# Pacing of the first-choice row gathers on the GpSimd queue at the end of the feed-forward block

A Trainium2 kernel in raw Bass, reviewed for correctness before it was run.

## The reference

~~~python
import numpy as np
import jax
import jax.numpy as jnp
def _softmax(x, axis=-1):
    return jax.nn.softmax(x, axis=axis)
def _gelu(x):
    return jax.nn.gelu(x, approximate=True)
def _silu(x):
    return jax.nn.silu(x)
def _sigmoid(x):
    return jax.nn.sigmoid(x)
def _layernorm(x, axis=-1, eps=1e-05):
    m = jnp.mean(x, axis=axis, keepdims=True)
    v = jnp.var(x, axis=axis, keepdims=True)
    return (x - m) / jnp.sqrt(v + eps)
def _scatter_add(tgt, idx, src, axis=0):
    return tgt.at[idx].add(src)
def _segment_sum(src, seg, n):
    return jax.ops.segment_sum(src, seg, n)
kernel_name = 'mk_decoder_preln_d1_seqx_r4_b5a06d'
def setup_inputs(seed: int=0):
    np.random.seed(seed)
    _w = jnp.asarray
    def _rec_inputs():
        import jax
        import jax.numpy as jnp
        _rk = jax.random.key(seed)
        x = 7.22e-05 + 1 * jax.random.normal(jax.random.fold_in(_rk, 1), (8, 256, 512), jnp.float32)
        _lenS = 256 - jax.random.randint(jax.random.fold_in(_rk, 7), (8,), 0, max(1, 256 // 4) + 1, jnp.int32)
        _lenS2 = 256 - jax.random.randint(jax.random.fold_in(_rk, 8), (8,), 0, max(1, 256 // 4) + 1, jnp.int32)
        _ctx_1024P = jax.random.normal(jax.random.fold_in(_rk, 11), (8, 16, 256), jnp.float32)
        _ctx_1024c = jax.random.dirichlet(jax.random.fold_in(_rk, 511), 0.3 * jnp.ones((16,), jnp.float32), (8, 256))
        _ctx_1024t = jnp.einsum('bsk,bkd->bsd', _ctx_1024c, _ctx_1024P)
        _ctx_1024t = _ctx_1024t * jax.lax.rsqrt(jnp.mean(jnp.square(_ctx_1024t)) + 1e-12) * 0.953939
        ctx_1024 = -1.39393e-06 + 0.999914 * (_ctx_1024t + 0.3 * jax.random.normal(jax.random.fold_in(_rk, 611), (8, 256, 256), jnp.float32))
        fside_BxSx2_0 = jax.random.uniform(jax.random.fold_in(_rk, 12), (8, 256, 2), jnp.float32, 0.0, 0.999707)
        return (x, ctx_1024, fside_BxSx2_0)
    x, ctx_1024, fside_BxSx2_0 = _rec_inputs()
    def _L0_attn_setup():
        import jax, jax.numpy as jnp
        import numpy as np
        HIDDEN = 512
        HEAD_DIM = 64
        N_HEADS = HIDDEN // HEAD_DIM
        ROT_DIM = HEAD_DIM // 2
        THETA = 10000.0
        SCALE_BASE = 512.0
        EPS = 1e-05
        B, S = (1, 512)
        def _rotate_half(t):
            x1 = t[..., 0::2]
            x2 = t[..., 1::2]
            return jnp.stack([-x2, x1], axis=-1).reshape(t.shape)
        def _xpos_rotary(q, k, seqlen):
            dim = ROT_DIM
            inv_freq = 1.0 / THETA ** (jnp.arange(0, dim, 2, dtype=jnp.float32) / dim)
            t = jnp.arange(seqlen, dtype=jnp.float32)
            freqs = t[:, None] * inv_freq[None, :]
            freqs = jnp.repeat(freqs, 2, axis=-1)
            base_scale = (jnp.arange(0, dim, 2, dtype=jnp.float32) + 0.4 * dim) / (1.4 * dim)
            power = (t - seqlen // 2) / SCALE_BASE
            scale = base_scale[None, :] ** power[:, None]
            scale = jnp.concatenate([scale, scale], axis=-1)
            cos, sin = (jnp.cos(freqs), jnp.sin(freqs))
            def apply(x, sc):
                xr, xp = (x[..., :dim], x[..., dim:])
                xr = xr * cos * sc + _rotate_half(xr) * sin * sc
                return jnp.concatenate([xr, xp], axis=-1)
            return (apply(q, scale), apply(k, 1.0 / scale))
        def _msr_forward(x, wqkv, wg, wo, gn_weight, gn_bias):
            b, s, _ = x.shape
            qkv = x @ wqkv.T
            qkv = qkv.reshape(b, s, N_HEADS, 3 * HEAD_DIM).transpose(0, 2, 1, 3)
            q, k, v = jnp.split(qkv, 3, axis=-1)
            q, k = _xpos_rotary(q, k, s)
            gamma = 1.0 - 2.0 ** (-5.0 - jnp.arange(N_HEADS, dtype=jnp.float32))
            idx = jnp.arange(s)
            nm = idx[:, None] - idx[None, :]
            decay = jnp.where(nm >= 0, gamma[:, None, None] ** jnp.maximum(nm, 0).astype(jnp.float32), 0.0)
            scores = jnp.einsum('bhid,bhjd->bhij', q, k) * decay
            ret = jnp.einsum('bhij,bhjd->bhid', scores, v)
            mean = ret.mean(axis=(2, 3), keepdims=True)
            var = ret.var(axis=(2, 3), keepdims=True)
            ret = (ret - mean) / jnp.sqrt(var + EPS)
            ret = ret * gn_weight[None, :, None, None] + gn_bias[None, :, None, None]
            y = ret.transpose(0, 2, 1, 3).reshape(b, s, HIDDEN)
            g = x @ wg.T
            mish = g * jnp.tanh(jax.nn.softplus(g))
            return mish * y @ wo.T
        key = jax.random.key(seed)
        ks = jax.random.split(key, 4)
        std = HIDDEN ** (-0.5)
        x = jax.random.normal(ks[0], (B, S, HIDDEN), jnp.float32)
        wqkv = jax.random.normal(ks[1], (3 * HIDDEN, HIDDEN), jnp.float32) * std
        wg = jax.random.normal(ks[2], (HIDDEN, HIDDEN), jnp.float32) * std
        wo = jax.random.normal(ks[3], (HIDDEN, HIDDEN), jnp.float32) * std
        gn_weight = jnp.ones((N_HEADS,), jnp.float32)
        gn_bias = jnp.zeros((N_HEADS,), jnp.float32)
        return {'x': x, 'wqkv': wqkv, 'wg': wg, 'wo': wo, 'gn_weight': gn_weight, 'gn_bias': gn_bias}
    _L0_attn_all = _L0_attn_setup()
    _L0_attn_in = {k: v for k, v in _L0_attn_all.items() if k in ('wqkv', 'wg', 'wo', 'gn_weight', 'gn_bias')}
    del _L0_attn_all
    def _L0_xattn_setup():
        import jax, jax.numpy as jnp
        import numpy as np
        DIM = 512
        CTX_DIM = 256
        N_HEADS = 32
        HEAD_DIM = DIM // N_HEADS
        POS_DIM = 2
        B, N, CTXN = (2, 512, 512)
        ROPE_BASE = 10000.0
        def apply_axial_rope(x, pos):
            b, n, h, d = x.shape
            p = pos.shape[-1]
            dpa = d // p
            half = dpa // 2
            freqs = ROPE_BASE ** (-jnp.arange(half, dtype=x.dtype) / half)
            ang = pos[..., :, None] * freqs
            cos = jnp.cos(ang)[:, :, None, :, :]
            sin = jnp.sin(ang)[:, :, None, :, :]
            xr = x.reshape(b, n, h, p, half, 2)
            x1, x2 = (xr[..., 0], xr[..., 1])
            out = jnp.stack([x1 * cos - x2 * sin, x1 * sin + x2 * cos], axis=-1)
            return out.reshape(b, n, h, d)
        key = jax.random.key(seed)
        ks = jax.random.split(key, 8)
        x = jax.random.normal(ks[0], (B, N, DIM), jnp.float32)
        ctx = jax.random.normal(ks[1], (B, CTXN, CTX_DIM), jnp.float32)
        pos_map = jax.random.uniform(ks[2], (B, N, POS_DIM), jnp.float32)
        ctx_pos_map = jax.random.uniform(ks[3], (B, CTXN, POS_DIM), jnp.float32)
        Wq = jax.random.normal(ks[4], (DIM, DIM), jnp.float32) / np.sqrt(DIM)
        Wkv = jax.random.normal(ks[5], (CTX_DIM, 2 * DIM), jnp.float32) / np.sqrt(CTX_DIM)
        Wout = jax.random.normal(ks[6], (DIM, DIM), jnp.float32) / np.sqrt(DIM)
        bout = jnp.zeros((DIM,), jnp.float32)
        return {'x': x, 'ctx': ctx, 'pos_map': pos_map, 'ctx_pos_map': ctx_pos_map, 'Wq': Wq, 'Wkv': Wkv, 'Wout': Wout, 'bout': bout}
    _L0_xattn_all = _L0_xattn_setup()
    _L0_xattn_in = {k: v for k, v in _L0_xattn_all.items() if k in ('Wq', 'Wkv', 'Wout', 'bout')}
    del _L0_xattn_all
    def _L0_ffn_setup():
        import jax, jax.numpy as jnp
        import numpy as np
        B, T, C = (2, 256, 512)
        E, TOPK = (8, 2)
        F_MOE = 352
        F_SHARED = 1408
        key = jax.random.key(seed)
        ks = jax.random.split(key, 9)
        s = 0.02
        return {'x': jax.random.normal(ks[0], (B, T, C), dtype=jnp.float32), 'gate_w': jax.random.normal(ks[1], (E, C), dtype=jnp.float32) * s, 'expert_fc1': jax.random.normal(ks[2], (E, F_MOE, C), dtype=jnp.float32) * s, 'expert_fc2': jax.random.normal(ks[3], (E, F_MOE, C), dtype=jnp.float32) * s, 'expert_proj': jax.random.normal(ks[4], (E, C, F_MOE), dtype=jnp.float32) * s, 'shared_fc1': jax.random.normal(ks[5], (F_SHARED, C), dtype=jnp.float32) * s, 'shared_fc2': jax.random.normal(ks[6], (F_SHARED, C), dtype=jnp.float32) * s, 'shared_proj': jax.random.normal(ks[7], (C, F_SHARED), dtype=jnp.float32) * s, 'shared_gate_w': jax.random.normal(ks[8], (1, C), dtype=jnp.float32) * s}
    _L0_ffn_all = _L0_ffn_setup()
    _L0_ffn_in = {k: v for k, v in _L0_ffn_all.items() if k in ('gate_w', 'expert_fc1', 'expert_fc2', 'expert_proj', 'shared_fc1', 'shared_fc2', 'shared_proj', 'shared_gate_w')}
    del _L0_ffn_all
    return {'x': x, 'ctx_1024': ctx_1024, 'fside_BxSx2_0': fside_BxSx2_0, 'L0_attn_wqkv': _L0_attn_in['wqkv'], 'L0_attn_wg': _L0_attn_in['wg'], 'L0_attn_wo': _L0_attn_in['wo'], 'L0_attn_gn_weight': _L0_attn_in['gn_weight'], 'L0_attn_gn_bias': _L0_attn_in['gn_bias'], 'L0_xattn_Wq': _L0_xattn_in['Wq'], 'L0_xattn_Wkv': _L0_xattn_in['Wkv'], 'L0_xattn_Wout': _L0_xattn_in['Wout'], 'L0_xattn_bout': _L0_xattn_in['bout'], 'L0_ffn_gate_w': _L0_ffn_in['gate_w'], 'L0_ffn_expert_fc1': _L0_ffn_in['expert_fc1'], 'L0_ffn_expert_fc2': _L0_ffn_in['expert_fc2'], 'L0_ffn_expert_proj': _L0_ffn_in['expert_proj'], 'L0_ffn_shared_fc1': _L0_ffn_in['shared_fc1'], 'L0_ffn_shared_fc2': _L0_ffn_in['shared_fc2'], 'L0_ffn_shared_proj': _L0_ffn_in['shared_proj'], 'L0_ffn_shared_gate_w': _L0_ffn_in['shared_gate_w']}
def reference(x, ctx_1024, fside_BxSx2_0, L0_attn_wqkv, L0_attn_wg, L0_attn_wo, L0_attn_gn_weight, L0_attn_gn_bias, L0_xattn_Wq, L0_xattn_Wkv, L0_xattn_Wout, L0_xattn_bout, L0_ffn_gate_w, L0_ffn_expert_fc1, L0_ffn_expert_fc2, L0_ffn_expert_proj, L0_ffn_shared_fc1, L0_ffn_shared_fc2, L0_ffn_shared_proj, L0_ffn_shared_gate_w):
    import jax
    import jax.numpy as jnp
    def _L0_attn_ref(x, wqkv, wg, wo, gn_weight, gn_bias):
        import jax, jax.numpy as jnp
        import numpy as np
        HIDDEN = 512
        HEAD_DIM = 64
        N_HEADS = HIDDEN // HEAD_DIM
        ROT_DIM = HEAD_DIM // 2
        THETA = 10000.0
        SCALE_BASE = 512.0
        EPS = 1e-05
        B, S = (1, 512)
        def _rotate_half(t):
            x1 = t[..., 0::2]
            x2 = t[..., 1::2]
            return jnp.stack([-x2, x1], axis=-1).reshape(t.shape)
        def _xpos_rotary(q, k, seqlen):
            dim = ROT_DIM
            inv_freq = 1.0 / THETA ** (jnp.arange(0, dim, 2, dtype=jnp.float32) / dim)
            t = jnp.arange(seqlen, dtype=jnp.float32)
            freqs = t[:, None] * inv_freq[None, :]
            freqs = jnp.repeat(freqs, 2, axis=-1)
            base_scale = (jnp.arange(0, dim, 2, dtype=jnp.float32) + 0.4 * dim) / (1.4 * dim)
            power = (t - seqlen // 2) / SCALE_BASE
            scale = base_scale[None, :] ** power[:, None]
            scale = jnp.concatenate([scale, scale], axis=-1)
            cos, sin = (jnp.cos(freqs), jnp.sin(freqs))
            def apply(x, sc):
                xr, xp = (x[..., :dim], x[..., dim:])
                xr = xr * cos * sc + _rotate_half(xr) * sin * sc
                return jnp.concatenate([xr, xp], axis=-1)
            return (apply(q, scale), apply(k, 1.0 / scale))
        def _msr_forward(x, wqkv, wg, wo, gn_weight, gn_bias):
            b, s, _ = x.shape
            qkv = x @ wqkv.T
            qkv = qkv.reshape(b, s, N_HEADS, 3 * HEAD_DIM).transpose(0, 2, 1, 3)
            q, k, v = jnp.split(qkv, 3, axis=-1)
            q, k = _xpos_rotary(q, k, s)
            gamma = 1.0 - 2.0 ** (-5.0 - jnp.arange(N_HEADS, dtype=jnp.float32))
            idx = jnp.arange(s)
            nm = idx[:, None] - idx[None, :]
            decay = jnp.where(nm >= 0, gamma[:, None, None] ** jnp.maximum(nm, 0).astype(jnp.float32), 0.0)
            scores = jnp.einsum('bhid,bhjd->bhij', q, k) * decay
            ret = jnp.einsum('bhij,bhjd->bhid', scores, v)
            mean = ret.mean(axis=(2, 3), keepdims=True)
            var = ret.var(axis=(2, 3), keepdims=True)
            ret = (ret - mean) / jnp.sqrt(var + EPS)
            ret = ret * gn_weight[None, :, None, None] + gn_bias[None, :, None, None]
            y = ret.transpose(0, 2, 1, 3).reshape(b, s, HIDDEN)
            g = x @ wg.T
            mish = g * jnp.tanh(jax.nn.softplus(g))
            return mish * y @ wo.T
        return _msr_forward(x, wqkv, wg, wo, gn_weight, gn_bias)
    def _L0_xattn_ref(x, ctx, pos_map, ctx_pos_map, Wq, Wkv, Wout, bout):
        import jax, jax.numpy as jnp
        import numpy as np
        DIM = 512
        CTX_DIM = 256
        N_HEADS = 32
        HEAD_DIM = DIM // N_HEADS
        POS_DIM = 2
        B, N, CTXN = (2, 512, 512)
        ROPE_BASE = 10000.0
        def apply_axial_rope(x, pos):
            b, n, h, d = x.shape
            p = pos.shape[-1]
            dpa = d // p
            half = dpa // 2
            freqs = ROPE_BASE ** (-jnp.arange(half, dtype=x.dtype) / half)
            ang = pos[..., :, None] * freqs
            cos = jnp.cos(ang)[:, :, None, :, :]
            sin = jnp.sin(ang)[:, :, None, :, :]
            xr = x.reshape(b, n, h, p, half, 2)
            x1, x2 = (xr[..., 0], xr[..., 1])
            out = jnp.stack([x1 * cos - x2 * sin, x1 * sin + x2 * cos], axis=-1)
            return out.reshape(b, n, h, d)
        b, n, _ = x.shape
        ctx_n = ctx.shape[1]
        q = (x @ Wq).reshape(b, n, N_HEADS, HEAD_DIM)
        k, v = jnp.split(ctx @ Wkv, 2, axis=-1)
        k = k.reshape(b, ctx_n, N_HEADS, HEAD_DIM)
        v = v.reshape(b, ctx_n, N_HEADS, HEAD_DIM)
        q = apply_axial_rope(q, pos_map)
        k = apply_axial_rope(k, ctx_pos_map)
        scale = 1.0 / np.sqrt(HEAD_DIM).astype(np.float32)
        logits = jnp.einsum('bqhd,bkhd->bhqk', q, k) * scale
        w = jax.nn.softmax(logits, axis=-1)
        attn = jnp.einsum('bhqk,bkhd->bqhd', w, v)
        attn = attn.reshape(b, n, N_HEADS * HEAD_DIM)
        return attn @ Wout + bout
    def _L0_ffn_ref(x, gate_w, expert_fc1, expert_fc2, expert_proj, shared_fc1, shared_fc2, shared_proj, shared_gate_w):
        import jax, jax.numpy as jnp
        import numpy as np
        B, T, C = (2, 256, 512)
        E, TOPK = (8, 2)
        F_MOE = 352
        F_SHARED = 1408
        b, t, c = x.shape
        xf = x.reshape(-1, c)
        n = xf.shape[0]
        router = xf @ gate_w.T
        probs = jax.nn.softmax(router.astype(jnp.float32), axis=1).astype(x.dtype)
        top_p, top_i = jax.lax.top_k(probs, TOPK)
        combine = jnp.zeros((n, E), dtype=x.dtype).at[jnp.arange(n)[:, None], top_i].set(top_p)
        h1 = jnp.einsum('nc,efc->enf', xf, expert_fc1)
        h2 = jnp.einsum('nc,efc->enf', xf, expert_fc2)
        h = jax.nn.silu(h1) * h2
        out_e = jnp.einsum('enf,ecf->enc', h, expert_proj)
        y = jnp.einsum('ne,enc->nc', combine, out_e)
        s1 = xf @ shared_fc1.T
        s2 = xf @ shared_fc2.T
        shared = jax.nn.silu(s1) * s2 @ shared_proj.T
        y = y + jax.nn.sigmoid(xf @ shared_gate_w.T) * shared
        return y.reshape(b, t, c)
    x = x + _L0_attn_ref(_layernorm(x, axis=-1), L0_attn_wqkv, L0_attn_wg, L0_attn_wo, L0_attn_gn_weight, L0_attn_gn_bias)
    x = x + _L0_xattn_ref(_layernorm(x, axis=-1), ctx_1024, fside_BxSx2_0, fside_BxSx2_0, L0_xattn_Wq, L0_xattn_Wkv, L0_xattn_Wout, L0_xattn_bout)
    x = x + _L0_ffn_ref(_layernorm(x, axis=-1), L0_ffn_gate_w, L0_ffn_expert_fc1, L0_ffn_expert_fc2, L0_ffn_expert_proj, L0_ffn_shared_fc1, L0_ffn_shared_fc2, L0_ffn_shared_proj, L0_ffn_shared_gate_w)
    return x
_drawn_inputs = setup_inputs
def setup_inputs(seed=0):
    import zlib
    import numpy as np
    out = dict(_drawn_inputs(seed))
    spreads = {'L0_attn_gn_weight': (1.0, 0.2),
     'L0_attn_gn_bias': (0.0, 0.1),
     'L0_xattn_bout': (0.0, 0.1)}
    factors = {'L0_ffn_gate_w': 7.543,
     'L0_ffn_expert_fc1': 6.499,
     'L0_ffn_expert_fc2': 6.367,
     'L0_ffn_expert_proj': 6.382,
     'L0_ffn_shared_gate_w': 64.0,
     'L0_ffn_shared_fc1': 8.0,
     'L0_ffn_shared_fc2': 8.0,
     'L0_ffn_shared_proj': 8.0}
    for name, (base, spread) in spreads.items():
        noise = np.random.default_rng([zlib.crc32(name.encode()), seed]).standard_normal(out[name].shape)
        drawn = base * np.exp(spread * noise) if base else spread * noise
        out[name] = jnp.asarray(drawn.astype(out[name].dtype))
    for name, factor in factors.items():
        out[name] = (out[name] * factor).astype(out[name].dtype)
    return out
~~~

## The kernel before

This version passed the check below.

Parts that the change does not touch are left out, as marked.

~~~python
from contextlib import ExitStack
import concourse.bass as bass
import numpy as np
from concourse import mybir
FP32 = mybir.dt.float32
FP32R = mybir.dt.float32r
FP16 = mybir.dt.float16
BF16 = mybir.dt.bfloat16
I32 = mybir.dt.int32
ALU = mybir.AluOpType
ACT = mybir.ActivationFunctionType
AX = mybir.AxisListType
P = 128
B, S, C = 8, 256, 512
NT = B * S // P
TB = S // P
KT = C // P
EPS = 1e-5
RH, RD, ROT = 8, 64, 32
XH, XD, CTXW = 32, 16, 256
CKT = CTXW // P
E, FE, FS = 8, 352, 1408
SLOTS = (2 * NT * P + E - 1 + E * (P - 1)) // P
# ... lines 24 to 37 left out
def retention(nc, X, slots, raws, table, x_dram, wa_dram, decay_dram, rot_dram, gn_dram, blk_dram, ident, ident_dram,
              wb_dram, pos_dram, freq_dram, pack_dram):
    TWO_PI = 2.0 * np.pi
    held = []
    with ExitStack() as mem:
        def sb(name, shape, dt=FP32):
            return mem.enter_context(nc.sbuf_tensor("a_" + name, shape, dt))
        def sem(name):
            held.append(nc.alloc_semaphore("a_" + name))
# ... lines 47 to 61 left out
        with nc.sbuf_tensor("a_csr", [P, 2, NT, P], FP32) as csr:
# ... lines 63 to 79 left out
        def pb(name, shape):
            return mem.enter_context(nc.psum_tensor("a_" + name, shape, FP32))
# ... lines 82 to 105 left out
        NPIECE = 5
# ... lines 107 to 277 left out
        def _(dve):
# ... lines 279 to 298 left out
            def rotate(c, gb, first=False):
# ... lines 300 to 306 left out
                H = ROT // 2
# ... lines 308 to 311 left out
            OWN_PROLOGUE, ANGLES, OWN = 3, 6, 12
            FIRST = OWN_PROLOGUE * 2 + ANGLES
            def angles(own):
# ... lines 315 to 320 left out
                ROUND = 1.5 * 2.0 ** 23
# ... lines 322 to 577 left out
def cross_attention(nc, X, Wa, Wb, raws, csT, wb_dram, ctx_dram, bout_dram, pack_dram, ident, held):
    VW = 32
    HP = XH // 2
    with ExitStack() as mem:
        def sb(name, shape, dt=FP32):
            return mem.enter_context(nc.sbuf_tensor("b_" + name, shape, dt))
        def sem(name):
            return nc.alloc_semaphore("b_" + name)
# ... lines 586 to 599 left out
        with nc.sbuf_tensor("b_bs", [P, 2, 2, S], FP32) as bs:
# ... lines 601 to 611 left out
        def pb(name, shape):
            return mem.enter_context(nc.psum_tensor("b_" + name, shape, FP32))
# ... lines 614 to 633 left out
        T, LAGS, LAGV = 16, 8, 11
        PLAN = [(32, "w", 1, (0, 1)), (33, "w", 1, (2,)), (34, "w", 1, (3,)), (-14, "k", 0, (0,)), (-13, "k", 0, (1,)),
# ... lines 636 to 639 left out
        PARTS = {"x": 1, "k": 2, "q": 4, "v": 2, "o": 1, "w": 4}
        ORDER = [use[:3] for use in PLAN if 0 in use[3]]
        ENDS = [use[:3] for use in PLAN if PARTS[use[1]] - 1 in use[3]]
        BANK = {use[1:]: n % 2 for n, use in enumerate(ORDER)}
        ROTATED = (("k", 0), ("k", 1), ("q", 0), ("q", 1))
        SUMS = (-12, -10, -7, -5)
# ... lines 646 to 844 left out
        def _(dve):
# ... lines 846 to 905 left out
            PER = 2 + 4 + 8
# ... lines 907 to 1070 left out
def feed_forward(nc, X, ws_dram, we_dram, gate_dram, const_dram, tri_dram, ident, out_dram):
    G = NT // 4
    HID = FS // P
    STEPS = HID * G
    LAG = 2
    UP = 2 * KT * FE
    PJ = 3 * C
    EW = UP + PJ
    PW = 3 * C
    RING = 3
    MAGIC = 1.5 * 2.0 ** 23
    rows_in = nc.dram_tensor("c_rows_in", (SLOTS * P, C), FP32).ap()
    rows_out = nc.dram_tensor("c_rows_out", (SLOTS * P, C), FP32).ap()
    with ExitStack() as mem:
        def sb(name, shape, dt=FP32, stack=mem):
            return stack.enter_context(nc.sbuf_tensor("c_" + name, shape, dt))
        def pb(name, shape, stack=mem):
            return stack.enter_context(nc.psum_tensor("c_" + name, shape, FP32))
        def sem(name):
            return nc.alloc_semaphore("c_" + name)
        with ExitStack() as view:
            eraw = sb("eraw", [P, RING, 2 * EW], FP32, view)
        with ExitStack() as view:
            sb("below", [P, 2, 2 * EW], FP32, view)
            late = sb("late", [P, NT, C], FP32, view)
        with ExitStack() as view:
            xn, graw = sb("xn", [P, NT, C], FP32, view), sb("graw", [P, KT, P], FP32, view)
            xh, gwh = sb("xh", [P, KT, NT * P], FP32R, view), sb("gwh", [P, KT, P], FP32R, view)
            xl, gwl = sb("xl", [P, KT, NT * P], FP32R, view), sb("gwl", [P, KT, P], FP32R, view)
        ring = sb("ring", [P, RING * 2 * EW], FP32R)
        with ExitStack() as view:
            wraw = sb("wraw", [P, 3, 2, PW], FP32, view)
        with ExitStack() as view:
            early, xe2 = sb("early", [P, NT, C], FP32, view), sb("xe2", [P, 2, C], FP32, view)
        w = sb("w", [P, 3, 2, PW], FP32R)
        with ExitStack() as view:
            s = sb("s", [P, 2, C], FP32, view)
            hh, hl = sb("hh", [P, 3, C], FP32R, view), sb("hl", [P, 3, C], FP32R, view)
        se = sb("se", [P, 2, 512])
        hTh, hTl = sb("hTh", [P, 2, 384], FP32R), sb("hTl", [P, 2, 384], FP32R)
        ye = sb("ye", [P, 3, C])
        xe = sb("xe", [P, 2, C])
        with ExitStack() as view:
            lg = sb("lg", [P, C], FP32, view)
        xTh, xTl = sb("xTh", [P, 2, C], FP32R), sb("xTl", [P, 2, C], FP32R)
        st, mv = sb("st", [P, 4, 6]), sb("mv", [P, 4, 2])
        var, rstd, spare, power = sb("var", [P, 4]), sb("rstd", [P, 4]), sb("spare", [P, 1]), sb("power", [P, 1])
        zero = sb("zero", [P, 1])
        L = sb("L", [P, NT, 16])
        const, tri, ones = sb("const", [P, 8 + 64 + 40 + 40]), sb("tri", [P, P]), sb("ones", [P, P])
        prob, work, chosen, hit = (sb(k, [P, NT, E]) for k in ("prob", "work", "chosen", "hit"))
        mask = sb("mask", [P, NT + 1, E])
        top, den, shared = sb("top", [P, NT]), sb("den", [P, NT]), sb("shared", [P, NT])
        gain = sb("gain", [P, 2, NT])
        rows = sb("rows", [P, 2, NT], I32)
        tiles_e, upto, base, below_e = sb("tiles_e", [P, E]), sb("upto", [P, E]), sb("base", [P, E]), sb("below_e", [P, E, E])
        owner, past = sb("owner", [P, 40]), sb("past", [P, 40, E - 1])
        words = sb("words", [P, 5])
        plan = sb("plan", [P, 16], I32)
        fc = pb("fc", [P, 2, 2, C])
        with ExitStack() as view:
            tp, rl = pb("tp", [P, 2, C], view), pb("rl", [P, C], view)
        with ExitStack() as view:
            eh, ey = pb("eh", [P, C], view), pb("ey", [P, 2, C], view)
        yp = pb("yp", [P, 3, C])
        with ExitStack() as view:
            rt = pb("rt", [P, 4, P], view)
        with ExitStack() as view:
            rank = pb("rank", [P, NT + 1, E], view)
        ex = pb("ex", [P, C])
        raw_in = [sem("raw_in%d" % k) for k in range(3)]
        const_in, stored = sem("const_in"), sem("stored")
        own_sem, presets = sem("dve_own"), sem("presets")
        var_done, rstd_done, xn_done = sem("var_done"), sem("rstd_done"), sem("xn_done")
        tx_done, xh_done, xl_done = sem("tx_done"), sem("xh_done"), sem("xl_done")
        gwh_done, gwl_done = sem("gwh_done"), sem("gwl_done")
        rl_done, lg_done, rt_done, L_done = sem("rl_done"), sem("lg_done"), sem("rt_done"), sem("L_done")
        shifted, exp_done, mask_done, rank_done, rows_done, plan_done = (
            sem(k) for k in ("shifted", "exp_done", "mask_done", "rank_done", "rows_done", "plan_done"))
        high_done, w_done = sem("high_done"), sem("w_done")
        fc_done, s_done, hf_done, hh_done, hl_done = (sem(k) for k in ("fc_done", "s_done", "hf_done", "hh_done", "hl_done"))
        ymm_done, added = sem("ymm_done"), sem("added")
        scattered = sem("scattered")
        ew_in, ew_done = [sem("ew_in%d" % k) for k in range(RING)], sem("ew_done")
        xe_in = [sem("xe_in%d" % k) for k in range(4)]
        te_done, xTh_done, xTl_done = sem("te_done"), sem("xTh_done"), sem("xTl_done")
        u1_done, u2_done, se_done, he_done = sem("u1_done"), sem("u2_done"), sem("se_done"), sem("he_done")
        th_done, hTh_done, hTl_done = sem("th_done"), sem("hTh_done"), sem("hTl_done")
        d_done, ye_done = sem("d_done"), sem("ye_done")
        ye_out = [sem("ye_out%d" % k) for k in range(3)]
        landed0, landed1 = sem("landed0"), [sem("landed1%d" % g) for g in range(G)]
        summed, freed = sem("summed"), sem("ring_freed")
        block = mem.enter_context(nc.Block())
        def rows_at(n):
            return (xe if n % 4 < 2 else xe2)[:, n % 2, :]
        def tile_of(idx):
            return 4 * (idx // 4 % G) + idx % 4
        @block.sync
        def _(sp):
            def piece(f):
                if f >= 3:
                    sp.wait_ge(ymm_done, 16 * (f - 2))
                sp.dma_start(wraw[:, f % 3, 1, :], ws_dram[f, :, :]).then_inc(raw_in[f % 3], 16)
            def load(n):
                if n >= 4:
                    sp.wait_ge(te_done, n - 3)
                sp.dma_start(rows_at(n), rows_in[n * P:(n + 1) * P, :]).then_inc(xe_in[n % 4], 16)
            piece(0)
            sp.dma_start(graw[:, :, :], gate_dram).then_inc(const_in, 16)
            sp.dma_start(const[:, :], const_dram).then_inc(const_in, 16)
            sp.dma_start(tri[:, :], tri_dram).then_inc(const_in, 16)
            piece(1)
            piece(2)
            sp.wait_ge(presets, 5)
            for n in range(0, SLOTS, 2):
                m = min(2, SLOTS - n)
                for table in (rows_in, rows_out):
                    part = table[n * P:(n + m) * P, :].rearrange("(n p) c -> p n c", p=P)
                    sp.dma_start(part, xe[:, 0:m, :]).then_inc(stored, 16)
            for f in range(3, HID):
                piece(f)
            sp.wait_ge(scattered, 16 * 2 * NT)
            load(0)
            load(1)
            sp.wait_ge(ymm_done, 4 * G * 9)
            for n in range(2, 6):
                load(n)
            for n in range(SLOTS):
                sp.wait_ge(ye_done, n + 1)
                sp.dma_start(rows_out[n * P:(n + 1) * P, :], ye[:, n % 3, :]).then_inc(ye_out[n % 3], 16)
                if n + 6 < SLOTS:
                    load(n + 6)
            for t in range(NT):
                sp.wait_ge(summed, NT + t + 1)
                sp.dma_start(out_dram[:, t, :], X[:, t, :]).then_inc(stored, 16)
            sp.wait_ge(stored, 32 * ((SLOTS + 1) // 2) + 16 * NT)
        @block.gpsimd
        def _(pool):
            def root(g):
                pool.wait_ge(var_done, g + 1)
                nc.gpsimd.tensor_tensor(rstd[:, :], var[:, :], power[:, :].to_broadcast([P, 4]), ALU.pow).then_inc(rstd_done, 1)
            def split(f):
                k = f % 3
                pool.wait_ge(raw_in[k], 16 * (f // 3 + 1))
                nc.gpsimd.tensor_tensor(w[:, k, 0, :], wraw[:, k, 1, :], zero[:, :].to_broadcast([P, PW]), ALU.add).then_inc(high_done, 1)
                pool.wait_ge(high_done, f + 1)
                nc.gpsimd.tensor_tensor(w[:, k, 1, :], wraw[:, k, 1, :], as_f32(w[:, k, 0, :]), ALU.subtract).then_inc(w_done, 1)
            def scatter(t):
                for k in range(2):
                    nc.gpsimd.indirect_dma_start(
                        out=rows_in, out_offset=bass.IndirectOffsetOnAxis(ap=rows[:, k, t:t + 1], axis=0),
                        in_=xn[:, t, :], in_offset=None).then_inc(scattered, 16)
            def fetch(e):
                nc.gpsimd.dma_start(eraw[:, e % RING, EW:2 * EW], we_dram[e, :, :]).then_inc(ew_in[e % RING], 16)
            def expert(e):
                k = e % RING
                pool.wait_ge(ew_in[k], 16 * (e // RING + 1))
                for part, (lo, hi) in enumerate(((0, UP), (UP, EW))):
                    high = ring[:, k * 2 * EW + lo:k * 2 * EW + hi]
                    low = ring[:, k * 2 * EW + EW + lo:k * 2 * EW + EW + hi]
                    raw = eraw[:, k, EW + lo:EW + hi]
                    nc.gpsimd.tensor_tensor(high, raw, zero[:, :].to_broadcast([P, hi - lo]), ALU.add).then_inc(high_done, 1)
                    pool.wait_ge(high_done, HID + 2 * e + part + 1)
                    nc.gpsimd.tensor_tensor(low, raw, as_f32(high), ALU.subtract).then_inc(ew_done, 1)
            def gather(t, k, into):
                nc.gpsimd.indirect_dma_start(
                    out=into[:, t, :], out_offset=None, in_=rows_out,
                    in_offset=bass.IndirectOffsetOnAxis(ap=rows[:, k, t:t + 1], axis=0)).then_inc(landed1[t // 4] if k else landed0, 16)
            nc.gpsimd.memset(power[:, :], -0.5).then_inc(presets, 1)
            nc.gpsimd.memset(zero[:, :], 0.0).then_inc(presets, 1)
            nc.gpsimd.memset(ones[:, :], 1.0).then_inc(presets, 1)
            nc.gpsimd.memset(mask[:, :, :], 0.0).then_inc(presets, 1)
            nc.gpsimd.memset(xe[:, :, :], 0.0).then_inc(presets, 1)
            pool.wait_ge(presets, 5)
            pool.sem_inc(d_done, 1)
            root(0)
            root(1)
            split(0)
            root(2)
            root(3)
            split(1)
            split(2)
            pool.wait_ge(rows_done, 1)
            pool.wait_ge(stored, 32 * ((SLOTS + 1) // 2))
            for f in range(3, 7):
                split(f)
                for t in range(4 * (f - 3), 4 * (f - 2)):
                    scatter(t)
            pool.wait_ge(scattered, 16 * 2 * NT)
            pool.wait_ge(rl_done, G)
            fetch(0)
            for f in range(7, HID):
                split(f)
            expert(0)
            pool.wait_ge(fc_done, STEPS)
            fetch(1)
            fetch(2)
            expert(1)
            expert(2)
            pool.wait_ge(plan_done, 1)
            for e in range(RING, E):
                done = pool.value_load(plan[0:1, e - RING:e - RING + 1], min_val=1, max_val=SLOTS)
                pool.wait_ge(d_done, done + 1)
                pool.sem_inc(freed, 1)
                fetch(e)
                expert(e)
            done = pool.value_load(plan[0:1, E - 2:E - 1], min_val=1, max_val=SLOTS)
            pool.wait_ge(ye_done, done + 3)
            pool.sem_inc(freed, 1)
            for t in range(NT):
                gather(t, 0, early)
            pool.wait_ge(ye_done, SLOTS + 3)
            for t in range(NT):
                gather(t, 1, late)
        @block.vector
        def _(dve):
            own = Chain(dve, own_sem)
            def wide(a):
                return a.rearrange("p (t o) -> p t o", o=1).to_broadcast([P, NT, E])
            keys = const[:, 0:E].rearrange("p (o e) -> p o e", o=1).to_broadcast([P, NT, E])
            lower = const[:, 8:72].rearrange("p (a b) -> p a b", a=E)
            count, weight = const[:, 72:112], const[:, 112:152]
            def statistics(g):
                for k in range(4):
                    last = nc.vector.bn_stats(out=st[:, k, :], in_=X[:, g * 4 + k, :])
                own.step(last)
                nc.vector.tensor_copy(spare[:, :], st[:, 0, 0:1])
                for k in range(4):
                    last = nc.vector.bn_aggr(out=mv[:, k, :], in_=st[:, k, :])
                own.step(last)
                nc.vector.tensor_scalar(var[:, :], mv[:, :, 1], EPS, None, ALU.add).then_inc(var_done, 1)
            def normalize(g):
                dve.wait_ge(rstd_done, g + 1)
                for k in range(4):
                    nc.vector.tensor_scalar(xn[:, g * 4 + k, :], X[:, g * 4 + k, :], mv[:, k, 0:1], rstd[:, k:k + 1],
                                            ALU.subtract, ALU.mult).then_inc(xn_done, 1)
            def low_x(g):
                for t in range(4 * g, 4 * g + 4):
                    dve.wait_ge(xh_done, t + 1)
                    at = slice(t * P, (t + 1) * P)
                    nc.vector.tensor_tensor(xl[:, :, at], tp[:, t % 2, :].rearrange("p (m s) -> p m s", s=P), as_f32(xh[:, :, at]),
                                            ALU.subtract).then_inc(xl_done, 1)
            def router_logits(g):
                dve.wait_ge(rt_done, g + 1)
                nc.vector.tensor_copy(L[:, 4 * g:4 * g + 4, :], rt[:, :, 0:16]).then_inc(L_done, 1)
            def shift():
                dve.wait_ge(L_done, G)
                own.step(nc.vector.tensor_reduce(out=top[:, :], in_=L[:, :, 0:E], op=ALU.max, axis=AX.X))
                nc.vector.tensor_tensor(prob[:, :, :], L[:, :, 0:E], wide(top[:, :]), ALU.subtract).then_inc(shifted, 1)
            def softmax():
                dve.wait_ge(exp_done, 1)
                own.step(nc.vector.tensor_scalar(shared[:, :], shared[:, :], 1.0, None, ALU.add))
                own.step(nc.vector.tensor_reduce(out=den[:, :], in_=prob[:, :, :], op=ALU.add, axis=AX.X))
                nc.vector.reciprocal(shared[:, :], shared[:, :])
                own.step(nc.vector.reciprocal(den[:, :], den[:, :]))
                own.step(nc.vector.tensor_tensor(prob[:, :, :], prob[:, :, :], wide(den[:, :]), ALU.mult))
            def pick(out, values):
                own.step(nc.vector.tensor_reduce(out=top[:, :], in_=values, op=ALU.max, axis=AX.X))
                own.step(nc.vector.tensor_tensor(hit[:, :, :], values, wide(top[:, :]), ALU.is_equal))
                own.step(nc.vector.tensor_tensor(hit[:, :, :], hit[:, :, :], keys, ALU.mult))
                own.step(nc.vector.tensor_reduce(out=top[:, :], in_=hit[:, :, :], op=ALU.max, axis=AX.X))
                own.step(nc.vector.tensor_tensor(out, hit[:, :, :], wide(top[:, :]), ALU.is_equal))
            def choose_first():
                dve.wait_ge(const_in, 48)
                pick(chosen[:, :, :], prob[:, :, :])
                own.step(nc.vector.scalar_tensor_tensor(out=work[:, :, :], in0=chosen[:, :, :], scalar=-2.0, in1=prob[:, :, :],
                                                        op0=ALU.mult, op1=ALU.add))
            def choose_second():
                dve.wait_ge(presets, 5)
                pick(work[:, :, :], work[:, :, :])
                nc.vector.tensor_tensor(mask[:, 0:NT, :], chosen[:, :, :], work[:, :, :], ALU.add).then_inc(mask_done, 1)
            def order_pair():
                dve.wait_ge(mask_done, 1)
                own.step(nc.vector.tensor_tensor(hit[:, :, :], mask[:, 0:NT, :], keys, ALU.mult))
                own.step(nc.vector.tensor_reduce(out=top[:, :], in_=hit[:, :, :], op=ALU.max, axis=AX.X))
                own.step(nc.vector.tensor_tensor(chosen[:, :, :], hit[:, :, :], wide(top[:, :]), ALU.is_equal))
                own.step(nc.vector.tensor_tensor(work[:, :, :], mask[:, 0:NT, :], chosen[:, :, :], ALU.subtract))
                for k, mark in enumerate((chosen, work)):
                    own.step(nc.vector.tensor_tensor(hit[:, :, :], mark[:, :, :], prob[:, :, :], ALU.mult))
                    own.step(nc.vector.tensor_reduce(out=gain[:, k, :], in_=hit[:, :, :], op=ALU.add, axis=AX.X))
            def slots():
                dve.wait_ge(rank_done, 1)
                own.step(nc.vector.tensor_scalar(tiles_e[:, :], rank[:, NT, :], 1.0, 1.0 / P, ALU.max, ALU.mult))
                own.step(nc.vector.tensor_scalar(tiles_e[:, :], tiles_e[:, :], 63.5 / P, MAGIC, ALU.add, ALU.add))
                own.step(nc.vector.tensor_scalar(tiles_e[:, :], tiles_e[:, :], -MAGIC, None, ALU.add))
                own.step(nc.vector.tensor_tensor(below_e[:, :, :], tiles_e[:, :].rearrange("p (o e) -> p o e", o=1).to_broadcast([P, E, E]),
                                                 lower, ALU.mult))
                own.step(nc.vector.tensor_reduce(out=upto[:, :], in_=below_e[:, :, :], op=ALU.add, axis=AX.X))
                own.step(nc.vector.tensor_tensor(base[:, :], upto[:, :], tiles_e[:, :], ALU.subtract))
            def positions():
                at = base[:, :].rearrange("p (o e) -> p o e", o=1).to_broadcast([P, NT, E])
                own.step(nc.vector.scalar_tensor_tensor(out=prob[:, :, :], in0=at, scalar=float(P), in1=rank[:, 0:NT, :],
                                                        op0=ALU.mult, op1=ALU.add))
                for k, mark in enumerate((chosen, work)):
                    own.step(nc.vector.tensor_tensor(hit[:, :, :], mark[:, :, :], prob[:, :, :], ALU.mult))
                    own.step(nc.vector.tensor_reduce(out=top[:, :], in_=hit[:, :, :], op=ALU.add, axis=AX.X))
                    last = nc.vector.tensor_copy(rows[:, k, :], top[:, :])
                    if k == 0:
                        own.step(last)
                last.then_inc(rows_done, 1)
            def owners():
                own.step(nc.vector.tensor_tensor(
                    past[:, :, :], count.rearrange("p (n o) -> p n o", o=1).to_broadcast([P, 40, E - 1]),
                    upto[:, 0:E - 1].rearrange("p (o e) -> p o e", o=1).to_broadcast([P, 40, E - 1]), ALU.is_ge))
                own.step(nc.vector.tensor_reduce(out=owner[:, :], in_=past[:, :, :], op=ALU.add, axis=AX.X))
                own.step(nc.vector.tensor_tensor(owner[:, :], owner[:, :], weight, ALU.mult))
                own.step(nc.vector.tensor_reduce(out=words[:, :], in_=owner[:, :].rearrange("p (a b) -> p a b", b=8), op=ALU.add, axis=AX.X))
                own.step(nc.vector.tensor_copy(plan[:, 0:E], upto[:, :]))
                nc.vector.tensor_copy(plan[:, E:E + 5], words[:, :]).then_inc(plan_done, 1)
            def hidden(n):
                dve.wait_ge(s_done, n + 1)
                nc.vector.tensor_tensor(s[:, n % 2, :], s[:, n % 2, :], fc[:, n % 2, 1, :], ALU.mult).then_inc(hf_done, 1)
            def low(n):
                dve.wait_ge(hh_done, n + 1)
                nc.vector.tensor_tensor(hl[:, n % 3, :], s[:, n % 2, :], as_f32(hh[:, n % 3, :]), ALU.subtract).then_inc(hl_done, 1)
            def add(n, k):
                dve.wait_ge(ymm_done, n * 4 + k + 1)
                t = tile_of(n * 4 + k)
                nc.vector.scalar_tensor_tensor(out=X[:, t, :], in0=yp[:, (n * 4 + k) % 3, :], scalar=shared[:, t:t + 1],
                                               in1=X[:, t, :], op0=ALU.mult, op1=ALU.add).then_inc(added, 1)
            def low_xT(n):
                dve.wait_ge(xTh_done, n + 1)
                nc.vector.tensor_tensor(xTl[:, n % 2, :], ex[:, :], as_f32(xTh[:, n % 2, :]), ALU.subtract).then_inc(xTl_done, 1)
            def gated(n):
                dve.wait_ge(se_done, n + 1)
                dve.wait_ge(u2_done, n + 1)
                nc.vector.tensor_tensor(se[:, n % 2, 0:FE], se[:, n % 2, 0:FE], fc[:, n % 2, 1, 0:FE], ALU.mult).then_inc(he_done, 1)
            def low_hT(n):
                dve.wait_ge(hTh_done, n + 1)
                nc.vector.tensor_tensor(hTl[:, n % 2, :], eh[:, 0:384], as_f32(hTh[:, n % 2, :]), ALU.subtract).then_inc(hTl_done, 1)
            statistics(0)
            normalize(0)
            statistics(1)
            dve.wait_ge(gwh_done, 1)
            nc.vector.tensor_tensor(gwl[:, :, :], graw[:, :, :], as_f32(gwh[:, :, :]), ALU.subtract).then_inc(gwl_done, 1)
            low_x(0)
            normalize(1)
            statistics(2)
            low_x(1)
            normalize(2)
            hidden(0)
            low(0)
            router_logits(0)
            low_x(2)
            statistics(3)
            normalize(3)
            hidden(1)
            low(1)
            router_logits(1)
            low_x(3)
            router_logits(2)
            router_logits(3)
            shift()
            softmax()
            for n in range(LAG, STEPS):
                add(n - LAG, 0)
                hidden(n)
                add(n - LAG, 1)
                low(n)
                add(n - LAG, 2)
                add(n - LAG, 3)
                if n == 2:
                    choose_first()
                if n == 3:
                    choose_second()
                if n == 4:
                    order_pair()
                if n == 6:
                    slots()
                if n == 7:
                    positions()
                if n == 8:
                    owners()
            low_xT(0)
            for k in range(4):
                add(STEPS - 2, k)
            low_xT(1)
            nc.vector.memset(se[:, :, FE:384], 0.0)
            gated(0)
            for k in range(4):
                add(STEPS - 1, k)
            for n in range(SLOTS):
                low_hT(n)
                if n + 1 < SLOTS:
                    gated(n + 1)
                if n + 2 < SLOTS:
                    low_xT(n + 2)
            for k, buffer in ((0, early), (1, late)):
                for t in range(NT):
                    if k:
                        dve.wait_ge(landed1[t // 4], 64)
                        dve.wait_ge(summed, t + 1)
                    else:
                        dve.wait_ge(landed0, 16 * NT)
                    nc.vector.scalar_tensor_tensor(out=X[:, t, :], in0=buffer[:, t, :], scalar=gain[:, k, t:t + 1],
                                                   in1=X[:, t, :], op0=ALU.mult, op1=ALU.add).then_inc(summed, 1)
        @block.scalar
        def _(act):
            def high_x(g):
                for t in range(4 * g, 4 * g + 4):
                    act.wait_ge(tx_done, t + 1)
                    nc.scalar.copy(xh[:, :, t * P:(t + 1) * P], tp[:, t % 2, :].rearrange("p (m s) -> p m s", s=P)).then_inc(xh_done, 1)
            def logits_out(g):
                act.wait_ge(rl_done, g + 1)
                if g:
                    act.wait_ge(rt_done, g)
                nc.scalar.copy(lg[:, :], rl[:, :]).then_inc(lg_done, 1)
            def silu(n):
                act.wait_ge(fc_done, n + 1)
                if n >= 2:
                    act.wait_ge(hl_done, n - 1)
# ... lines 1482 to 1683 left out
PAIRED = [2 * i + c for c in range(2) for i in range(ROT // 2)] + list(range(ROT, RD))
# ... lines 1685 to 1710 left out
def layout_feed_forward(i):
# ... lines 1712 to 1726 left out
    const = np.tile(const.astype(np.float32), (P, 1))
    tri = np.triu(np.ones((P, P), np.float32), 1)
    return {"c_ws": ws, "c_we": np.stack(experts), "c_gate": tiles(gates), "c_const": const, "c_tri": tri}
def layout_attention(i):
# ... lines 1731 to 1737 left out
    freq = np.tile(np.float32(10000.0) ** (-np.arange(4, dtype=np.float32) / np.float32(4)), (P, 2, 1)).astype(np.float32)
    bout = np.broadcast_to(i["L0_xattn_bout"], (P, C))
    return {"b_w": w, "b_ctx": ctx, "b_pos": pos, "b_freq": freq, "b_bout": bout}
def decoder_layer(nc, ins, out_dram):
    with ExitStack() as mem:
        X = mem.enter_context(nc.sbuf_tensor("residual", [P, NT, C], FP32))
        ident = mem.enter_context(nc.sbuf_tensor("identity", [P, P], FP32))
        pack = nc.dram_tensor("b_pack", (B, 2, 3 * XD + 2, XH // 2, 2, S), FP32).ap()
        with ExitStack() as attn:
            table = attn.enter_context(nc.sbuf_tensor("table", [P, 2, NT * P], FP32))
            Wa = attn.enter_context(nc.sbuf_tensor("weights_a", [P, 6, 2048], FP32R))
            with nc.sbuf_tensor("weights_raw", [P, 3, 2048], FP32) as raws:
                pass
            Wb = attn.enter_context(nc.sbuf_tensor("weights_b", [P, 4, 2048], FP32R))
# ... lines 1752 to 1756 left out
def kernel(**inputs):
# ... lines 1758 to 1764 left out
    for name, a in arrays.items():
        feeds[f"in_{name}"] = np.ascontiguousarray(a)
        ins[name] = nc.dram_tensor(f"in_{name}", a.shape, mybir.dt.from_np(a.dtype), kind="ExternalInput").ap()
    out = nc.dram_tensor("out_0", (P, NT, C), FP32, kind="ExternalOutput").ap()
# ... lines 1769 to 1772 left out
~~~

## The change

GpSimd gathers sixteen tiles of first-choice rows from `rows_out` into `early`, then sixteen second-choice tiles into `late`. The change keeps at most two first-choice gathers outstanding. From the third on, each gather waits until the count on `landed0` covers the gather two before it. The vector engine's full-count wait before it adds the rows stays as it was.

~~~diff
--- before.py
+++ after.py
@@ -1277,8 +1277,10 @@
             done = pool.value_load(plan[0:1, E - 2:E - 1], min_val=1, max_val=SLOTS)
             pool.wait_ge(ye_done, done + 3)
             pool.sem_inc(freed, 1)
             for t in range(NT):
+                if t >= 2:
+                    pool.wait_ge(landed0, 16 * (t - 1))
                 gather(t, 0, early)
             pool.wait_ge(ye_done, SLOTS + 3)
             for t in range(NT):
                 gather(t, 1, late)
~~~

## The check

The check is the build for the chip, then a run in the instruction-level simulator with its race detector on. The run must end, and the outputs must be finite and agree with the reference within bounds. The ways it can end:

A. it passes
B. a data race: two accesses to the same memory (SBUF, PSUM or DRAM) that nothing orders, a PSUM bank conflict among them
C. a semaphore race: a wait that different increments can meet, or an increment or clear that is not ordered with a wait and can change what the wait sees
D. deadlock or hang: instructions wait on each other for ever, whether the build finds the cycle, the simulator stops, or the run times out
E. NaN or inf turns up in an output or on the way
F. wrong values: finite, but they differ from the reference by more than the check allows
G. a read of memory that was never written or still holds another tile's data, or an access out of bounds
H. the build refuses the kernel: no space, an operand or instruction that the hardware rules do not allow, or a check of the builder such as low-precision accumulation
I. the chip stops the program with an error

## The review, before the run

NT = 8·256/128 = 16, G = 4, SLOTS = 5119 // 128 = 39. Only the `gather(t, 0, early)` loop on GpSimd changes.

**Counts and deadlock.** Each gather adds 16 to `landed0`. Before gather t, gathers 0..t-1 have been issued, so at most 16·t can arrive, and the wait asks for 16·(t-1). At t = 2 that is 16 of 32; at t = 15 it is 224 of 240. No wait asks for an increment that has yet to be issued, and the DMAs do not depend on Pool's later instructions. The final count is 256, which `dve.wait_ge(landed0, 16 * NT)` expects. No cycle and no shortfall.

**Which increments meet the new wait.** This is the place that deserves the least trust.
- `gather` issues `indirect_dma_start(...).then_inc(... landed0, 16)`, and every k = 0 gather uses the same semaphore.
- At t = 2, gathers 0 and 1 are both in flight with no wait between them, and Pool waits for 16. Gather 0's increments can meet that, or gather 1's, or a mixture such as nine from one and seven from the other.
- The Trainium skill's DMA page says the 16 counts come from SDMA engines that finish independently. It warns that when two DMAs in flight share a semaphore, an intermediate threshold can pass before the earlier one has landed, and asks for one semaphore per in-flight slot.
- Issue on one GpSimd queue does not order completions, so nothing closes this.
- The pattern repeats at each t. After the wait for 16, gather 1 may be unfinished and gather 2 joins it. The wait for 32 then has 48 possible increments behind it, and gather 2's are not ordered against it. In all, 14 waits are ambiguous.
- No data is consumed on the strength of this wait, so the numbers would survive. The ambiguity is in the semaphore itself, which a race detector over semaphores should report.

**How the rest of the kernel avoids this.**
- Loads and row stores that overlap take a semaphore per slot: `raw_in[f % 3]`, `xe_in[n % 4]`, `ew_in[e % RING]`, `ye_out[n % 3]`.
- Shared semaphores are waited on only at the total of everything outstanding: `const_in` at 48 and `scattered` at `16 * 2 * NT`. Pool's wait on `stored` comes at the full zero-fill count.
- The second gathers use `landed1[t // 4]`, four gathers per semaphore, each waited on at 64.
- `landed0` was waited on only at 256, even for the vector engine's first tile. The new wait is the first at a partial count with several DMAs in flight.

**Memory.**
- `early` overlays the shared-expert weights: `early` plus `xe2` is 36 KiB, the same as `w`. Its first write still follows `pool.wait_ge(ye_done, done + 3)`, long after the shared matmuls. Safe.
- Gathers write disjoint slices `early[:, t, :]`. They read `rows[:, 0, t]`, which Pool ordered with `rows_done`, and `rows_out`, covered by the same `ye_done` wait. Unchanged.
- The vector engine reads `early` only after 256, the sum of all gathers, so no partial tile is read.
- `late` gathers are merely issued later. Their `ye_done` and `landed1` waits still hold.
- PSUM is untouched.

**Shapes, dtypes, numerics, uninitialised reads.** None change. `16 * (t - 1)` is a Python constant at build, and a Pool wait on a semaphore its own DMA raises already appears with `scattered`. The only cost is less overlap between gathers.

**What could let it pass.** The detector would have to treat GpSimd DMAs on one queue as completing in order. The split of `landed1` into four semaphores and the all-or-nothing use of `landed0` suggest it does not.

Chances: A 0.13, B 0.03, C 0.79, D 0.02, E 0.005, F 0.01, G 0.005, H 0.005, I 0.005.

Forecast: C.

## The result

The version failed with a semaphore race.

~~~text
SemaphoreRace: Pool (I-6411) waits for semaphore $203 c_landed0 >= 16, which can be met by Pool (I-6405) (incremented it to 16) and also by Pool (I-6408) (incremented it to 32): on hardware the wait may pass after either.
~~~

## The repair

A later version passed the same check. Against the failing version:

~~~diff
--- before.py
+++ after.py
@@ -1152,19 +1152,19 @@
         ymm_done, added = sem("ymm_done"), sem("added")
         scattered = sem("scattered")
         ew_in, ew_done = [sem("ew_in%d" % k) for k in range(RING)], sem("ew_done")
         xe_in = [sem("xe_in%d" % k) for k in range(4)]
         te_done, xTh_done, xTl_done = sem("te_done"), sem("xTh_done"), sem("xTl_done")
         u1_done, u2_done, se_done, he_done = sem("u1_done"), sem("u2_done"), sem("se_done"), sem("he_done")
         th_done, hTh_done, hTl_done = sem("th_done"), sem("hTh_done"), sem("hTl_done")
         d_done, ye_done = sem("d_done"), sem("ye_done")
         ye_out = [sem("ye_out%d" % k) for k in range(3)]
-        landed0, landed1 = sem("landed0"), [sem("landed1%d" % g) for g in range(G)]
+        landed0, landed1 = [sem("landed00"), sem("landed01")], [sem("landed1%d" % g) for g in range(G)]
         summed, freed = sem("summed"), sem("ring_freed")
         block = mem.enter_context(nc.Block())
         def rows_at(n):
             return (xe if n % 4 < 2 else xe2)[:, n % 2, :]
         def tile_of(idx):
             return 4 * (idx // 4 % G) + idx % 4
         @block.sync
         def _(sp):
             def piece(f):
@@ -1229,19 +1229,19 @@
                     high = ring[:, k * 2 * EW + lo:k * 2 * EW + hi]
                     low = ring[:, k * 2 * EW + EW + lo:k * 2 * EW + EW + hi]
                     raw = eraw[:, k, EW + lo:EW + hi]
                     nc.gpsimd.tensor_tensor(high, raw, zero[:, :].to_broadcast([P, hi - lo]), ALU.add).then_inc(high_done, 1)
                     pool.wait_ge(high_done, HID + 2 * e + part + 1)
                     nc.gpsimd.tensor_tensor(low, raw, as_f32(high), ALU.subtract).then_inc(ew_done, 1)
             def gather(t, k, into):
                 nc.gpsimd.indirect_dma_start(
                     out=into[:, t, :], out_offset=None, in_=rows_out,
-                    in_offset=bass.IndirectOffsetOnAxis(ap=rows[:, k, t:t + 1], axis=0)).then_inc(landed1[t // 4] if k else landed0, 16)
+                    in_offset=bass.IndirectOffsetOnAxis(ap=rows[:, k, t:t + 1], axis=0)).then_inc(landed1[t // 4] if k else landed0[t % 2], 16)
             nc.gpsimd.memset(power[:, :], -0.5).then_inc(presets, 1)
             nc.gpsimd.memset(zero[:, :], 0.0).then_inc(presets, 1)
             nc.gpsimd.memset(ones[:, :], 1.0).then_inc(presets, 1)
             nc.gpsimd.memset(mask[:, :, :], 0.0).then_inc(presets, 1)
             nc.gpsimd.memset(xe[:, :, :], 0.0).then_inc(presets, 1)
             pool.wait_ge(presets, 5)
             pool.sem_inc(d_done, 1)
             root(0)
             root(1)
@@ -1273,19 +1273,19 @@
                 pool.wait_ge(d_done, done + 1)
                 pool.sem_inc(freed, 1)
                 fetch(e)
                 expert(e)
             done = pool.value_load(plan[0:1, E - 2:E - 1], min_val=1, max_val=SLOTS)
             pool.wait_ge(ye_done, done + 3)
             pool.sem_inc(freed, 1)
             for t in range(NT):
                 if t >= 2:
-                    pool.wait_ge(landed0, 16 * (t - 1))
+                    pool.wait_ge(landed0[t % 2], 16 * (t // 2))
                 gather(t, 0, early)
             pool.wait_ge(ye_done, SLOTS + 3)
             for t in range(NT):
                 gather(t, 1, late)
         @block.vector
         def _(dve):
             own = Chain(dve, own_sem)
             def wide(a):
                 return a.rearrange("p (t o) -> p t o", o=1).to_broadcast([P, NT, E])
@@ -1457,19 +1457,19 @@
                     gated(n + 1)
                 if n + 2 < SLOTS:
                     low_xT(n + 2)
             for k, buffer in ((0, early), (1, late)):
                 for t in range(NT):
                     if k:
                         dve.wait_ge(landed1[t // 4], 64)
                         dve.wait_ge(summed, t + 1)
                     else:
-                        dve.wait_ge(landed0, 16 * NT)
+                        dve.wait_ge(landed0[t % 2], 16 * (t // 2 + 1))
                     nc.vector.scalar_tensor_tensor(out=X[:, t, :], in0=buffer[:, t, :], scalar=gain[:, k, t:t + 1],
                                                    in1=X[:, t, :], op0=ALU.mult, op1=ALU.add).then_inc(summed, 1)
         @block.scalar
         def _(act):
             def high_x(g):
                 for t in range(4 * g, 4 * g + 4):
                     act.wait_ge(tx_done, t + 1)
                     nc.scalar.copy(xh[:, :, t * P:(t + 1) * P], tp[:, t % 2, :].rearrange("p (m s) -> p m s", s=P)).then_inc(xh_done, 1)
             def logits_out(g):
~~~

## Why

The added lines are:

`if t >= 2:`
`    pool.wait_ge(landed0, 16 * (t - 1))`

In the failing version every first-choice gather raises the same semaphore, through `.then_inc(landed1[t // 4] if k else landed0, 16)`. With `NT` equal to 16, gathers 0 to 15 all add to `landed0`.

**How the message comes about.** At t = 0 and t = 1 there is no wait, so Pool issues gathers 0 and 1 back to back. At t = 2 it waits for `16 * (2 - 1)`, which is 16. This is the only Pool wait on `landed0` at 16; the next one asks for 32. The waiter in the message, `Pool (I-6411) waits for semaphore $203 c_landed0 >= 16`, is therefore the wait before gather 2.

Only gathers 0 and 1 have been issued by then. The two increments named, I-6405 "(incremented it to 16)" and I-6408 "(incremented it to 32)", must be theirs. In the simulated order one of them brought the count to 16 and the other to 32. Nothing orders the two completions, so either could have come first and satisfied the wait. A wait that two unordered increments can meet is what the tool reports.

The pattern continues. Before gather t, up to 16·t counts have been issued and the wait asks for 16·(t−1). That is less than the total issued for every t from 2 to 15, which makes 14 waits of this kind. The run names only the one at 16.

**The repair.** Three of the four edited lines work together:

- `landed0` becomes a list, `[sem("landed00"), sem("landed01")]`.
- Gather t raises `landed0[t % 2]`.
- Pool waits with `pool.wait_ge(landed0[t % 2], 16 * (t // 2))`.

Before gather t, exactly t // 2 earlier gathers of the same parity have been issued, so the threshold equals everything that semaphore can hold. At t = 2 it is 16 of 16 from gather 0. At t = 3 it is 16 of 16 from gather 1. At t = 15 it is 112 of 112. Each semaphore then has at most one gather in flight, and the wait means that gather t−2 has landed whole. This cures the ambiguity. It also makes the pacing exact, with at most two first-choice gathers outstanding.

The vector engine's line had to change because `landed0` is no longer one semaphore. The new `dve.wait_ge(landed0[t % 2], 16 * (t // 2 + 1))` is safe because of the Pool wait. Gather t+2, the next to raise that semaphore, is issued only after Pool has seen the same value. The last waits ask for 128 on each semaphore.

Going tile by tile there was a choice. Waiting for 128 on both semaphores before the first add would also follow from the counts (not run). The per-tile form lets the adds begin before all sixteen gathers have landed. The `landed1` arm of `gather` and the `late` loop are unchanged.

Dropping the added wait returns the version that passed. Waiting for `16 * t` on one semaphore would remove the ambiguity by asking for every gather issued so far before the next one is issued (not run).

**Not settled.** The run does not show what the failing version would have computed, nor whether pacing the gathers gains any time.

## On a chip

By the Trainium skill's DMA page, the SDMA engines that carry one transfer finish independently, so on a chip the wait for 16 could pass on a mixture of counts from gathers 0 and 1 while neither has landed whole. By the code, the harm would be loose pacing and not wrong values: the gathers write disjoint slices of `early`, and the vector engine reads them only after `16 * NT`. No run on a chip is shown.

## The review in hindsight

The review was right in both letter and cause. The deciding step was to ask which increments could meet the first new wait: "At t = 2, gathers 0 and 1 are both in flight with no wait between them, and Pool waits for 16." The tool's message names that wait and two increments.

It also kept the question of data apart from the question of the semaphore. It showed that the vector engine's wait at 256 protects `early`, which argued against a data race or wrong values there, and it still forecast failure because the wait itself was ambiguous.

Comparing the new wait with the other DMA waits printed for this block, which use a semaphore per slot or the full outstanding count, gave independent support. The repair adopts the per-slot form. No real flaw shows in the steps that led to the forecast.

## What to carry to other kernels

When a change adds a wait on a DMA semaphore, compare the threshold with the total of all increments that can have been issued on it, from any queue, before the wait passes. If the threshold is lower and several of those DMAs are in flight with nothing ordering them, different increments can meet the wait, even when all the DMAs come from one queue and no data depends on it. To keep N transfers in flight, give each slot its own semaphore and wait for that slot's full count before issuing the slot's next transfer, so that a semaphore never has two transfers outstanding. A counter that was safe while it was waited on only at its final total may not be safe for partial waits.
